# A change to a kernel

A Trainium2 kernel in raw Bass for eight cores. Each change is traced through the code before it is run; then its result is given, and at the end why.

## The inputs

From the reference program:

~~~python
kernel_name = 'mk_sandwich_d1_jaxref_1024_8283ee'
def setup_inputs(seed: int = 0):
    np.random.seed(seed)
    _w = jnp.asarray
    def _L0_attn_setup():
        import jax, jax.numpy as jnp
        import numpy as np
        D_MODEL = 1024
        N_HEADS = 16
        HEAD_DIM = 64
        WINDOW = 512
        ROPE_BASE = 10000.0
        def _rope_tables(L, hd, dtype):
            inv_freq = 1.0 / ROPE_BASE ** (jnp.arange(0, hd, 2, dtype=jnp.float32) / hd)
            freqs = jnp.arange(L, dtype=jnp.float32)[:, None] * inv_freq[None, :]
            cos = jnp.repeat(jnp.cos(freqs), 2, axis=-1).astype(dtype)
            sin = jnp.repeat(jnp.sin(freqs), 2, axis=-1).astype(dtype)
            return (cos, sin)
        def _rotate_half(x):
            x1 = x[..., ::2]
            x2 = x[..., 1::2]
            return jnp.stack((-x2, x1), axis=-1).reshape(x.shape)
        key = jax.random.key(seed)
        k1, k2, k3 = jax.random.split(key, 3)
        x = jax.random.normal(k1, (1, 4096, D_MODEL), jnp.float32)
        w_qkv = jax.random.normal(k2, (D_MODEL, 3 * D_MODEL), jnp.float32) * 0.02
        w_out = jax.random.normal(k3, (D_MODEL, D_MODEL), jnp.float32) * 0.02
        return {'x': x, 'w_qkv': w_qkv, 'w_out': w_out}
    _L0_attn_in = _L0_attn_setup()
    def _L0_ffn_setup():
        import jax, jax.numpy as jnp
        import numpy as np
        DIM = 1024
        def _reference_tuple_inner(x, W_r, W_k, W_v, mu_r, mu_k):
            B, T, C = x.shape
            x_prev = jnp.concatenate([jnp.zeros((B, 1, C), x.dtype), x[:, :-1, :]], axis=1)
            xr = mu_r * x + (1.0 - mu_r) * x_prev
            xk = mu_k * x + (1.0 - mu_k) * x_prev
            r = jax.nn.sigmoid(jnp.einsum('btc,dc->btd', xr, W_r))
            k = jnp.einsum('btc,dc->btd', xk, W_k)
            k_act = jnp.square(jax.nn.relu(k))
            out = r * jnp.einsum('btc,dc->btd', k_act, W_v)
            new_state = x[:, -1, :]
            return (out, new_state)
        key = jax.random.key(seed)
        ks = jax.random.split(key, 6)
        B, T, C = (8, 2048, DIM)
        x = jax.random.normal(ks[0], (B, T, C), dtype=jnp.float32)
        s = 1.0 / np.sqrt(C)
        W_r = jax.random.uniform(ks[1], (C, C), jnp.float32, -s, s)
        W_k = jax.random.uniform(ks[2], (C, C), jnp.float32, -s, s)
        W_v = jax.random.uniform(ks[3], (C, C), jnp.float32, -s, s)
        mu_r = jax.random.uniform(ks[4], (C,), jnp.float32)
        mu_k = jax.random.uniform(ks[5], (C,), jnp.float32)
        return {'x': x, 'W_r': W_r, 'W_k': W_k, 'W_v': W_v, 'mu_r': mu_r, 'mu_k': mu_k}
    _L0_ffn_in = _L0_ffn_setup()
    _d = {
        "L0_attn_x": _L0_attn_in["x"],
        "L0_attn_w_qkv": _L0_attn_in["w_qkv"],
        "L0_attn_w_out": _L0_attn_in["w_out"],
        "L0_ffn_W_r": _L0_ffn_in["W_r"],
        "L0_ffn_W_k": _L0_ffn_in["W_k"],
        "L0_ffn_W_v": _L0_ffn_in["W_v"],
        "L0_ffn_mu_r": _L0_ffn_in["mu_r"],
        "L0_ffn_mu_k": _L0_ffn_in["mu_k"],
    }
    _x0 = _d["L0_attn_x"]
    _d["L0_attn_x"] = jax.random.normal(jax.random.fold_in(jax.random.key(seed), 1), (4, 4096, 1024), dtype=_x0.dtype)
    del _x0
    return _d
~~~

## The kernel

This version passes the check below. Parts that the changes do not touch are left out, as marked.

~~~python
import numpy as np
import ml_dtypes
import concourse.bass as bass
import concourse.mybir as mybir
from concourse.bass_utils import run_bass_kernel_spmd
from contextlib import ExitStack
F32 = mybir.dt.float32
BF16 = mybir.dt.bfloat16
AF = mybir.ActivationFunctionType
ALU = mybir.AluOpType
AX = mybir.AxisListType
bfloat16 = ml_dtypes.bfloat16
D = 1024
NH = 16
HD = 64
EXT = 2560
NT = 20
QT0 = 3
NQ = NT - QT0
OUT_T = 2048
MASKV = -1e30
EPS = 1e-5
R = 6
XR = 5
RV = 6
PR = 4
TS = 16
SEMS = (
# ... lines 29 to 31 left out
    "mv1", "rstd1", "xln", "mm", "free0", "free1", "free2", "free3", "free4", "free5", "free6", "free7", "nat",
    "sc", "mx", "ex", "pt0", "pt1", "pt2", "pt3", "av", "oev",
    "mv2", "rstd2", "nb2", "t1n", "x2",
    "ld0", "ld1", "ld2", "ld3", "ld4", "mix0", "res0", "res1", "res2", "res3", "res4", "res5", "mv3", "rstd3", "xl2", "dif", "mix", "relu", "sig", "mv4", "rstd4", "nb4", "t2", "ob", "obv", "nbv", "store0", "store1", "store2", "store3", "store4", "store5",
)
MM_SLOT = {"x": -2, "k0": 1, "k1": 2, "q0": 3, "kt": 5, "q1": 6, "v0": 8, "qt": 9, "v1": 11, "ot": 40,
           "w0": 44, "w1": 47}
STEP_SLOT = {"xload": -17, "tabload": -21, "stats1": -8, "rstd1": -7, "norm1": -6, "stats2a": 46,
             "stats2b": 48, "rstd2": 48, "nb2": 49, "apply2": 51, "add2": 52, "spill": 54}
HEAD_SLOT = {
# ... lines 42 to 52 left out
KG = 27
QG = 37
V0_SLOT = {"0": 59, "1": 60, "2": 62, "3": 64}
S_OFF = 12
EX_LAG = 2
PT_LAG = 3
AV_LAG = 9
OEV_LAG = 10
# ... lines 61 to 64 left out
UNITS = [("fk", 0), ("fk", 1), ("fk", 2), ("fk", 3), ("fk", 4), ("fk", 5), ("fk", 6), ("fk", 7), ("fr", 0), ("fr", 1),
         ("fr", 2), ("fr", 3), ("fv", 0), ("fv", 1), ("fr", 4), ("fr", 5), ("fv", 2), ("fv", 3), ("fr", 6),
         ("fr", 7), ("fv", 4), ("fv", 5), ("fv", 6), ("fv", 7)]
EARLY_SLOT = {"stats3": 54, "rstd3": 56, "norm3": 58, "tx": 60}
MASK_OFF = 7
ITEM0 = {1: 320, 2: 345, 3: 369}
ITEM_STEP = {1: 3, 2: 2, 3: 3}
ITEM_SLOT = {"ld": -6, "stats3": -1, "rstd3": -1, "norm3": 1, "tx": 3}
MIX_START = {1: 337, 2: 358, 3: 382}
MIX_STEP = {1: 3, 2: 3, 3: 3}
DIF0 = 182
DIF_STEP = 16
POOL_STEP = 3
DIF_LEAD = 3
OUT_LAG = {"ff": 2, "rstd4": 2, "nb4": 3, "t2": 3, "ob": 5, "store": 12, "res": 0}
WF_SLOT = {"wfk": 305, "wfr": 316, "wfv": 327}
WF_STEP = 2
CAST0 = 80
CAST_STEP = 8
FULL_SLOT = 334
SPLIT = 640
HEAD_END = 59
N_FIRST = -30
def slot_table():
    table = {}
# ... lines 90 to 107 left out
        sup, o = divmod(i - 1, 4)
        for what, off in ITEM_SLOT.items():
            table[(what, ITEM0[sup] + ITEM_STEP[sup] * o + off)] = i
    for c in range(8):
        for sup in range(1, 4):
            n = MIX_START[sup] + MIX_STEP[sup] * c // 2
            table[("mix", n)] = 8 * sup + c
            table[("dif", n - DIF_LEAD)] = 8 * sup + c
        table[("dif", DIF0 + DIF_STEP * c)] = c
        for step in range(4):
            table[("pmix", DIF0 + DIF_STEP * c + POOL_STEP * (step + 1))] = 4 * c + step
    for sup in range(4):
# ... lines 120 to 138 left out
AT = slot_table()
N_LAST = max(max(n for what, n in AT), TS * (NT - 1) + S_OFF + 15 + max(AV_LAG, OEV_LAG)) + 1
def tile_at(n, what):
    return AT.get((what, n))
HEAD_USES = {}
MM_ORDER = ("x", "k0", "k1", "q0", "kt", "q1", "vc", "v0", "qt", "v1", "ot", "w0", "w1", "tx", "fk", "fr", "fv")
def mm_units():
    table, uses, open_uses, count = {}, {}, {}, 0
# ... lines 147 to 172 left out
MMI = mm_units()
def rope_units():
    table = {}
    for n in range(N_FIRST, N_LAST):
        for i, kind in enumerate(("k0", "k1", "q0", "q1")):
            t = tile_at(n, kind)
            if t is not None:
                table[(t, i)] = len(table)
    return table
ROPE = rope_units()
def mm_no(kind, t):
    return MMI[(kind, t)][0] + 1
def pair_no(t, p):
    return (t - QT0) * 8 + p
def head_at(n, lag):
    t, h = divmod(n - lag - S_OFF, TS)
    return (t, h) if QT0 <= t < NT else None
def head_no(t, h):
    return (t - QT0) * 16 + h
def group_no(t, g):
    return (t - QT0) * 2 + g
def rope_no(t, i):
    return ROPE[(t, i)]
def build_nc():
    nc = bass.Bass("TRN2", target_bir_lowering=False)
    d_x = nc.dram_tensor("x_ext", [EXT, D], F32, kind="ExternalInput").ap()
    d_wqkv = nc.dram_tensor("wqkv", [D, 3 * D], F32, kind="ExternalInput").ap()
    d_wout = nc.dram_tensor("wout", [D, D], F32, kind="ExternalInput").ap()
    d_wr = nc.dram_tensor("wr", [D, D], F32, kind="ExternalInput").ap()
    d_wk = nc.dram_tensor("wk", [D, D], F32, kind="ExternalInput").ap()
    d_wv = nc.dram_tensor("wv", [D, D], F32, kind="ExternalInput").ap()
    d_tabs = nc.dram_tensor("tabs", [128, EXT], F32, kind="ExternalInput").ap()
    d_mus = nc.dram_tensor("mus", [128, 16], F32, kind="ExternalInput").ap()
    d_consts = nc.dram_tensor("consts", [128, 8], F32, kind="ExternalInput").ap()
    d_ident = nc.dram_tensor("ident", [128, 128], BF16, kind="ExternalInput").ap()
    d_mq = nc.dram_tensor("mq", [128, 5 * 640], BF16, kind="ExternalInput").ap()
    d_out = nc.dram_tensor("out", [OUT_T, D], F32, kind="ExternalOutput").ap()
    d_wff = nc.dram_tensor("wff", [3, D, D], BF16, kind="Internal").ap()
    d_spill = nc.dram_tensor("x2spill", [NQ * 128, D], F32, kind="Internal").ap()
    es = ExitStack()
    S = {n: es.enter_context(nc.semaphore(n)) for n in SEMS}
# ... lines 214 to 220 left out
    with es:
        consts = es.enter_context(nc.sbuf_tensor("sb_consts", [128, 8], F32))
        mus = es.enter_context(nc.sbuf_tensor("sb_mus", [128, 16], F32))
        ident = es.enter_context(nc.sbuf_tensor("sb_ident", [128, 128], BF16))
        wbig = es.enter_context(nc.sbuf_tensor("wbig", [128, 24 * 1024], BF16))
        CE = consts[:, 2:3]
        CH = consts[:, 3:4]
        def wslice(base, c, lo, n):
            return wbig[:, base * 8192 + c * 1024 + lo:base * 8192 + c * 1024 + lo + n]
        with ExitStack() as p1:
            def sb(name, shape, dt):
                return p1.enter_context(nc.sbuf_tensor(name, shape, dt))
# ... lines 233 to 241 left out
            x2T = sb("x2T", [128, 2 * 8 * 520], BF16)
# ... lines 243 to 246 left out
            PT = sb("PT", [128, PR * 1280], BF16)
# ... lines 248 to 254 left out
            st1 = sb("st1", [128, 32], F32)
            st2 = sb("st2", [128, 32], F32)
            st3 = sb("st3", [128, 32], F32)
            st4 = sb("st4", [128, 32], F32)
            PS = p1.enter_context(nc.psum_tensor("PS", [128, 4096], F32))
# ... lines 260 to 272 left out
            xr_half = (xr0[:, 0:4096], PT[:, 0:4096])
            x2_home = (0, 0, 4160, 0)
            mixf = xl2a.ap().bitcast(F32)
            ffb = sneg[:, 0:2048]
            kTf = kT.ap().bitcast(F32)
            rb = qEO.ap().bitcast(F32)
            vf = v_nat.ap().bitcast(F32)
            def mm_col(kind, t):
                return MMI[(kind, t)][1] * 512
            def empty_sem(kind, t):
                return S["free%d" % MMI[(kind, t)][1]]
            def empty_cnt(kind, t):
                return MMI[(kind, t)][2] + 1
            def wait_bank(pe, kind, t):
                bank, uses = MMI[(kind, t)][1:]
                if uses > 0:
                    pe.wait_ge(S["free%d" % bank], uses)
                if bank < 4 and uses == HEAD_USES.get(bank, 0):
                    pe.wait_ge(S["mx"], NQ * 16)
            def wait_head(pe, bank):
                if HEAD_USES.get(bank, 0) > 0:
                    pe.wait_ge(S["free%d" % bank], HEAD_USES[bank])
            def xsem(t):
                return S[("x0", "x1", "x2r", "x3", "x4")[t % XR]]
            def ptsem(pr):
                return S["pt%d" % (pr % PR)]
            def tabsem(t):
                return S["tab%d" % (t % 4)]
            def spsem(t):
                return S["spA"] if t % 2 == 0 else S["spB"]
            def odd_even_cnt(t, first):
                return 16 * ((t - first) // 2 + 1)
            def x_tile(t):
                return xb[:, (t % XR) * 1024:(t % XR) * 1024 + 1024]
            def xlt_part(t, lo, n):
                if t < 2:
                    return t1h[:, t * 1024 + lo:t * 1024 + lo + n]
                if t < 4:
                    return (onat if t == 2 else oTs)[:, lo:lo + n]
                return xlt[:, (t % 2) * 1024 + lo:(t % 2) * 1024 + lo + n]
            def stat(tab, t, k, n):
                return tab[:, (t % 2) * 16 + k:(t % 2) * 16 + k + n]
# ... lines 315 to 328 left out
            def x2_tile(i):
                if i < 5:
                    return x_tile(i + QT0)
                if i < 9:
                    home = (tmpAB, tmpAB, xb, xb)[i - 5]
                    j = (i - 5) % 2
                else:
                    j = (i - 9) % 3 - 1
                    home = xb if j < 0 else tmpAB
                    j = 2 if j < 0 else j
                return home[:, j * 1024:(j + 1) * 1024]
            def xl2_part(i, lo, n):
                if i < 5:
                    return xl2a[:, lo:lo + n]
                return kqnat[:, (i % 2) * 1024 + lo:(i % 2) * 1024 + lo + n]
            def res_tile(g):
                return (kTf if g % 6 < 3 else vf)[:, (g % 3) * 1024:(g % 3) * 1024 + 1024]
            def stat2(tab, i, k, n):
                return tab[:, (i % 2) * 16 + k:(i % 2) * 16 + k + n]
            def spilled(eng, i):
                eng.wait_ge(spsem(i + QT0), odd_even_cnt(i + QT0, QT0))
            def sync_program(sync):
                for dst, src in ((consts, d_consts), (ident, d_ident), (mus, d_mus)):
                    sync.dma_start(out=dst[:], in_=src).then_inc(S["setup"], 16)
                for n in range(N_FIRST, N_LAST):
# ... lines 354 to 421 left out
                    g = tile_at(n, "res")
# ... lines 423 to 433 left out
                    if g is not None:
                        if g == 15:
                            sync.wait_ge(S["obv"], 1)
                            sync.dma_start(out=d_out[g * 128:(g + 1) * 128, 0:SPLIT],
                                           in_=res_tile(g)[:, 0:SPLIT]).then_inc(S["store3"], 16)
                        lo = SPLIT if g == 15 else 0
                        sync.wait_ge(S["ob"], g + 1)
                        sync.dma_start(out=d_out[g * 128:(g + 1) * 128, lo:1024], in_=res_tile(g)[:, lo:1024]).then_inc(
                            S["store%d" % (g % 6)], 16)
                for g in range(10, 16):
                    sync.wait_ge(S["store%d" % (g % 6)], 16 * (g // 6 + 1) + (16 if g == 15 else 0))
            def transposes(pe, kind, t, src, base):
                col = 2 * mm_col(kind, t)
                for c in range(8):
                    last = pe.transpose(PSb[:, col + c * 128:col + (c + 1) * 128],
                                        src[:, base + c * 128:base + (c + 1) * 128], ident[:])
                last.then_inc(S["mm"], 1)
            def product(pe, kind, t, base, lo):
                col = mm_col(kind, t)
                for c in range(8):
                    last = pe.matmul(PSf[:, col:col + 512], xlt_part(t, c * 128, 128),
                                     wslice(base, c, lo, 512), start=(c == 0), stop=(c == 7))
                last.then_inc(S["mm"], 1)
            def inputs(pe, t):
                wait_bank(pe, "x", t)
                pe.wait_ge(S["xln"], t + 1)
                transposes(pe, "x", t, xln, (t % 2) * 1024)
            def partial(pe, kind, t, base, lo, cc):
                col = mm_col(kind, t)
                for c in (2 * cc, 2 * cc + 1):
                    last = pe.matmul(PSf[:, col:col + 512], xlt_part(t, c * 128, 128),
                                     wslice(base, c, lo, 512), start=(c == 0), stop=(c == 7))
                if cc == 3:
                    last.then_inc(S["mm"], 1)
            def head_keys(pe):
                for cc in range(4):
                    pe.wait_ge(S["wk%d" % cc], 16)
                    for t in range(3):
                        if cc == 0:
                            wait_bank(pe, "k0", t)
                            wait_bank(pe, "k1", t)
                            pe.wait_ge(empty_sem("x", t), empty_cnt("x", t))
                        partial(pe, "k0", t, 1, 0, cc)
                        partial(pe, "k1", t, 1, 512, cc)
                    if cc == 1:
                        inputs(pe, 3)
            def head_queries(pe):
                for cc in range(4):
                    pe.wait_ge(S["wq%d" % cc], 16)
                    if cc == 0:
                        wait_bank(pe, "q0", QT0)
                        wait_bank(pe, "q1", QT0)
                    partial(pe, "q0", QT0, 0, 0, cc)
                    partial(pe, "q1", QT0, 0, 512, cc)
            def head_values(pe, cc):
                pe.wait_ge(S["wv%d" % cc], 16)
                if cc == 0:
                    wait_bank(pe, "v0", 0)
                    wait_bank(pe, "v1", 0)
                partial(pe, "v0", 0, 2, 0, cc)
                partial(pe, "v1", 0, 2, 512, cc)
# ... lines 495 to 498 left out
                    pe.wait_ge(empty_sem("qt", t), empty_cnt("qt", t))
# ... lines 500 to 532 left out
            def tensor_program(pe):
                pe.wait_ge(S["setup"], 48)
                for n in range(N_FIRST, N_LAST):
# ... lines 536 to 562 left out
                    t = tile_at(n, "q1")
# ... lines 564 to 573 left out
                    t = tile_at(n, "qt")
# ... lines 575 to 608 left out
                    i = tile_at(n, "tx")
# ... lines 610 to 618 left out
                    if u is not None:
# ... lines 620 to 622 left out
                        if u == 0:
                            pe.wait_ge(S["mix0"], 32)
                        elif j == 0:
                            pe.wait_ge(S["mix"], sup)
                        wait_bank(pe, "fk", u)
                        col = mm_col("fk", u)
                        for c in range(8):
                            last = pe.matmul(PSf[:, col:col + 512], wslice(1, c, j * 128, 128),
                                             xk_home[sup][:, c * 512:c * 512 + 512], start=(c == 0), stop=(c == 7))
                        last.then_inc(S["mm"], 1)
                    u = tile_at(n, "fr")
                    if u is not None:
                        sup, j = divmod(u, 8)
                        o, h = divmod(j, 2)
                        if u == 0:
                            pe.wait_ge(S["wfr"], 64)
                        wait_bank(pe, "fr", u)
                        col = mm_col("fr", u)
                        for c in range(8):
                            last = pe.matmul(PSf[:, col:col + 512],
# ... lines 643 to 691 left out
            def stats3(ve, i):
                if i < 5:
                    ve.wait_ge(S["x2"], i + 1)
                else:
                    ve.wait_ge(S["ld%d" % ((i - 5) % 5)], 16 * ((i - 5) // 5 + 1))
                ve.bn_stats(stat2(st3, i, 0, 6), x2_tile(i)[:, 0:512])
                ve.bn_stats(stat2(st3, i, 6, 6), x2_tile(i)[:, 512:1024])
                ve.drain()
                ve.bn_aggr(stat2(st3, i, 12, 2), stat2(st3, i, 0, 12)).then_inc(S["mv3"], 1)
            def norm3(ve, i):
                ve.wait_ge(S["rstd3"], i + 1)
                if 1 <= i < 5:
                    ve.wait_ge(S["mm"], mm_no("tx", i - 1))
                elif i >= 7:
                    ve.wait_ge(S["mm"], mm_no("tx", i - 2))
                elif i >= 5:
                    ve.wait_ge(S["mm"], mm_no("qt", NT - 1))
                ve.tensor_scalar(xl2_part(i, 0, 1024), x2_tile(i), stat2(st3, i, 12, 1),
                                 stat2(st3, i, 14, 1), ALU.subtract, ALU.mult).then_inc(S["xl2"], 1)
            def mix_chunk(ve, u):
                sup, c = divmod(u, 8)
                cur = x2_home[sup]
                if c == 0:
                    ve.wait_ge(empty_sem("tx", 4 + 4 * sup), empty_cnt("tx", 4 + 4 * sup))
                    if sup == 1:
                        ve.wait_ge(S["av"], NQ * 8)
                        for pr in range(NQ * 8 - PR, NQ * 8):
                            ve.wait_ge(ptsem(pr), 16 * (pr // PR + 1))
                    if sup >= 2:
                        ve.wait_ge(S["mm"], mm_no("fr", (sup - 2) * 8 + 7))
                d = xr_half[sup % 2][:, c * 512:(c + 1) * 512]
                xp = bass.AP(x2T, cur + c * 520 + 7, [[8320, 128], [1, 512]])
                ve.wait_ge(S["dif"], u + 1)
                ve.scalar_tensor_tensor(xk_home[sup][:, c * 512:(c + 1) * 512], d, mus[:, 8 + c:9 + c], xp,
                                        ALU.mult, ALU.add)
                last = ve.scalar_tensor_tensor(d, d, mus[:, c:c + 1], xp, ALU.mult, ALU.add)
                if c == 7:
                    last.then_inc(S["mix"], 1)
            def difference(gp, u):
                sup, c = divmod(u, 8)
                cur = x2_home[sup]
                if c == 0:
                    gp.wait_ge(empty_sem("tx", 4 + 4 * sup), empty_cnt("tx", 4 + 4 * sup))
                    if sup == 1:
                        gp.wait_ge(S["av"], NQ * 8)
                    if sup >= 2:
                        gp.wait_ge(S["mm"], mm_no("fr", (sup - 2) * 8 + 7))
                        gp.tensor_copy(bass.AP(x2T, cur + 7, [[8320, 128], [520, 8], [1, 1]]),
                                       bass.AP(x2T, x2_home[sup - 1] + 519, [[8320, 128], [520, 8], [1, 1]]))
                        gp.drain()
                gp.tensor_tensor(xr_half[sup % 2][:, c * 512:(c + 1) * 512],
                                 bass.AP(x2T, cur + c * 520 + 8, [[8320, 128], [1, 512]]),
                                 bass.AP(x2T, cur + c * 520 + 7, [[8320, 128], [1, 512]]),
                                 ALU.subtract).then_inc(S["dif"], 1)
            def pool_mix(gp, v):
                c, step = divmod(v, 4)
                d = xr_half[0][:, c * 512:(c + 1) * 512]
                xp = bass.AP(x2T, c * 520 + 7, [[8320, 128], [1, 512]])
                if step == 0:
                    gp.wait_ge(S["dif"], c + 1)
                    if c == 0:
                        gp.wait_ge(S["mm"], mm_no("tx", 4))
                if v > 0:
                    gp.wait_ge(S["mix0"], v)
                if step == 0:
                    gp.tensor_scalar(mixf[:], d, mus[:, 8 + c:9 + c], 1.0, ALU.mult, ALU.mult).then_inc(S["mix0"], 1)
                elif step == 1:
                    gp.tensor_tensor(xk_home[0][:, c * 512:(c + 1) * 512], mixf[:], xp,
                                     ALU.add).then_inc(S["mix0"], 1)
                elif step == 2:
                    gp.tensor_scalar(mixf[:], d, mus[:, c:c + 1], 1.0, ALU.mult, ALU.mult).then_inc(S["mix0"], 1)
                else:
                    gp.tensor_tensor(d, mixf[:], xp, ALU.add).then_inc(S["mix0"], 1)
                    if c == 7:
                        gp.wait_ge(S["mix0"], 32)
                        gp.tensor_copy(bass.AP(x2T, 7, [[8320, 128], [520, 8], [1, 1]]),
                                       bass.AP(x2T, 519, [[8320, 128], [520, 8], [1, 1]])).then_inc(S["mix0"], 1)
            def ff_out(ve, u):
                g, h = divmod(u, 2)
                col = mm_col("fv", u)
                ve.wait_ge(S["mm"], mm_no("fv", u))
                ve.wait_ge(S["sig"], u + 1)
                if u == 0:
                    ve.wait_ge(S["ex"], NQ * 16)
                if h == 0 and g >= 2:
                    ve.wait_ge(S["ob"], g - 1)
                fo = (g % 2) * 1024 + h * 512
                ve.tensor_tensor(ffb[:, fo:fo + 512], PSf[:, col:col + 512],
                                 rb[:, (u % 4) * 512:(u % 4) * 512 + 512], ALU.mult).then_inc(empty_sem("fv", u), 1)
                ve.drain()
                ve.bn_stats(stat2(st4, g, 6 * h, 6), ffb[:, fo:fo + 512])
                if h == 1:
                    ve.drain()
                    ve.bn_aggr(stat2(st4, g, 12, 2), stat2(st4, g, 0, 12)).then_inc(S["mv4"], 1)
            def vector_program(ve):
                for n in range(N_FIRST, N_LAST):
# ... lines 788 to 831 left out
                    if t is not None:
                        ve.wait_ge(empty_sem("w1", t), empty_cnt("w1", t))
                        ve.bn_stats(stat(st2, t, 6, 6), t1[:, 512:1024])
                        ve.drain()
                        ve.bn_aggr(stat(st2, t, 12, 2), stat(st2, t, 0, 12)).then_inc(S["mv2"], 1)
                    i = tile_at(n, "norm3")
                    if i is not None:
                        norm3(ve, i)
                    i = tile_at(n, "stats3")
                    if i is not None:
# ... lines 842 to 845 left out
                    g = tile_at(n, "nb4")
                    if g == 15:
# ... lines 848 to 851 left out
                        ve.tensor_scalar(left, left, stat2(st4, g, 12, 1), stat2(st4, g, 14, 1),
                                         ALU.subtract, ALU.mult)
                        ve.wait_ge(S["res3"], 16 * (g // 6 + 1))
                        ve.drain()
                        ve.tensor_tensor(res_tile(g)[:, 0:SPLIT], res_tile(g)[:, 0:SPLIT], left,
                                         ALU.add).then_inc(S["obv"], 1)
                    u = tile_at(n, "mix")
                    if u is not None:
                        mix_chunk(ve, u)
            def rstd_of(sc, tab, t, done):
                sc.activation(stat(tab, t, 14, 1), stat(tab, t, 13, 1), AF.Ln, bias=CE, scale=1.0)
                sc.drain()
                sc.activation(stat(tab, t, 14, 1), stat(tab, t, 14, 1), AF.Exp, bias=0.0, scale=CH).then_inc(S[done], 1)
# ... lines 865 to 880 left out
            def x2T_out(sc, i):
                col = 2 * mm_col("tx", i)
                sc.wait_ge(S["mm"], mm_no("tx", i))
                src = PSb[:, col:col + 1024].rearrange("p (c f) -> p c f", c=8)
                if i == 0:
                    dst = bass.AP(x2T, 7, [[8320, 128], [520, 8], [1, 1]])
                    src = src[:, :, 127:128]
                else:
                    sup, o = divmod(i - 1, 4)
                    if o == 0 and sup == 1:
                        sc.wait_ge(S["mix0"], 33)
                    if o == 0 and sup == 2:
                        sc.wait_ge(S["mm"], mm_no("fk", 7))
                    if o == 0 and sup == 3:
                        sc.wait_ge(S["mix"], 1)
                        sc.wait_ge(S["dif"], 17)
                    dst = bass.AP(x2T, x2_home[sup] + 8 + o * 128, [[8320, 128], [520, 8], [1, 128]])
                sc.activation(dst, src, AF.Copy).then_inc(empty_sem("tx", i), 1)
            def kact_out(sc, u):
                sup, j = divmod(u, 8)
                col = mm_col("fk", u)
                sc.wait_ge(S["mm"], mm_no("fk", u))
                sc.activation(PSf[:, col:col + 512], PSf[:, col:col + 512], AF.Relu).then_inc(S["relu"], 1)
                sc.wait_ge(S["relu"], u + 1)
                if sup > 0 and j == 0:
                    sc.wait_ge(S["mm"], mm_no("fv", sup * 8 - 1))
                sc.activation(kaT[:, j * 512:(j + 1) * 512], PSf[:, col:col + 512],
                              AF.Square).then_inc(empty_sem("fk", u), 1)
            def sig_out(sc, u):
                col = mm_col("fr", u)
                r = rb[:, (u % 4) * 512:(u % 4) * 512 + 512]
                sc.wait_ge(S["mm"], mm_no("fr", u))
                if u == 0:
                    sc.wait_ge(S["mx"], NQ * 16)
                if u >= 4:
                    sc.wait_ge(empty_sem("fv", u - 4), empty_cnt("fv", u - 4))
                sc.activation(r, PSf[:, col:col + 512], AF.Exp, bias=0.0, scale=-1.0).then_inc(empty_sem("fr", u), 1)
                sc.drain()
                sc.activation(r, r, AF.Ln, bias=1.0, scale=1.0)
                sc.drain()
                sc.activation(r, r, AF.Exp, bias=0.0, scale=-1.0).then_inc(S["sig"], 1)
            def scalar_program(sc):
                sc.wait_ge(S["setup"], 48)
                for n in range(N_FIRST, N_LAST):
# ... lines 925 to 950 left out
                    t = tile_at(n, "qt")
# ... lines 952 to 957 left out
                                      AF.Copy).then_inc(empty_sem("qt", t), 1)
# ... lines 959 to 963 left out
                    for h, kind in enumerate(("w0", "w1")):
                        t = tile_at(n, kind)
                        if t is not None:
                            col = mm_col(kind, t)
                            sc.wait_ge(S["mm"], mm_no(kind, t))
                            if t > QT0 and h == 0:
                                sc.wait_ge(S["x2"], t - QT0)
                            sc.activation(t1[:, h * 512:h * 512 + 512], PSf[:, col:col + 512],
                                          AF.Copy).then_inc(empty_sem(kind, t), 1)
                    u = tile_at(n, "fk")
                    if u is not None:
                        kact_out(sc, u)
                    u = tile_at(n, "fr")
                    if u is not None:
                        sig_out(sc, u)
                    i = tile_at(n, "tx")
                    if i is not None:
                        x2T_out(sc, i)
                    t = tile_at(n, "rstd1")
                    if t is not None:
                        sc.wait_ge(S["mv1"], t + 1)
                        rstd_of(sc, st1, t, "rstd1")
                    t = tile_at(n, "rstd2")
                    if t is not None:
                        sc.wait_ge(S["mv2"], t - QT0 + 1)
                        rstd_of(sc, st2, t, "rstd2")
                    t = tile_at(n, "apply2")
                    if t is not None:
                        sc.wait_ge(S["nb2"], t - QT0 + 1)
                        sc.activation(t1[:], t1[:], AF.Identity, bias=stat(st2, t, 15, 1),
                                      scale=stat(st2, t, 14, 1)).then_inc(S["t1n"], 1)
                    i = tile_at(n, "rstd3")
                    if i is not None:
                        sc.wait_ge(S["mv3"], i + 1)
                        rstd_of(sc, st3, i, "rstd3")
                    g = tile_at(n, "rstd4")
                    if g is not None:
                        sc.wait_ge(S["mv4"], g + 1)
                        rstd_of(sc, st4, g, "rstd4")
                    g = tile_at(n, "t2")
                    if g is not None:
                        fo = (g % 2) * 1024 + (SPLIT if g == 15 else 0)
                        end = (g % 2) * 1024 + 1024
                        if g == 15:
                            sc.wait_ge(S["nbv"], 1)
                        else:
                            sc.wait_ge(S["nb4"], g + 1)
                        sc.activation(ffb[:, fo:end], ffb[:, fo:end], AF.Identity,
                                      bias=stat2(st4, g, 15, 1), scale=stat2(st4, g, 14, 1)).then_inc(S["t2"], 1)
            def weight_load(gp, dst, src, sem, chunks=True):
                for c in range(4):
                    gp.dma_start(out=dst[:, 2 * c:2 * c + 2, :], in_=src[:, 2 * c:2 * c + 2, :]).then_inc(
                        S[sem + str(c) if chunks else sem], 16)
            def gpsimd_program(gp):
# ... lines 1018 to 1026 left out
                for n in range(N_FIRST, N_LAST):
                    for i, kind in ((0, "k0"), (1, "k1"), (2, "q0"), (3, "q1")):
                        t = tile_at(n, kind)
                        if t is not None:
# ... lines 1031 to 1034 left out
                            if i == 0 and t > 1:
                                gp.wait_ge(S["mm"], mm_no("kt", 0 if t == 2 else t - 1))
                            if i == 2:
                                gp.wait_ge(S["mm"], mm_no("qt", t - 1) if t > QT0 else mm_no("kt", 1))
                            gp.tensor_tensor(dst[:, (i % 2) * 512:(i % 2) * 512 + 512], tmpA[:, toff:toff + 512],
                                             tmpB[:, toff:toff + 512], ALU.add).then_inc(S["nat"], 1)
                    t = tile_at(n, "nb2")
                    if t is not None:
                        gp.wait_ge(S["rstd2"], t - QT0 + 1)
                        gp.tensor_scalar(stat(st2, t, 15, 1), stat(st2, t, 12, 1), stat(st2, t, 14, 1), -1.0,
                                         ALU.mult, ALU.mult).then_inc(S["nb2"], 1)
                    u = tile_at(n, "dif")
                    if u is not None:
                        difference(gp, u)
                    v = tile_at(n, "pmix")
                    if v is not None:
                        pool_mix(gp, v)
                    t = tile_at(n, "add2")
                    if t is not None:
                        gp.wait_ge(S["t1n"], t - QT0 + 1)
                        gp.tensor_tensor(x_tile(t), x_tile(t), t1[:], ALU.add).then_inc(S["x2"], 1)
                    i = tile_at(n, "cast")
# ... lines 1057 to 1059 left out
                                     in_=(d_wk, d_wr, d_wv)[m][r * 128:(r + 1) * 128, :]).then_inc(
                            S[("castk", "castr", "castv")[m]], 16)
                    g = tile_at(n, "nb4")
                    if g is not None and g < 15:
                        gp.wait_ge(S["rstd4"], g + 1)
                        gp.tensor_scalar(stat2(st4, g, 15, 1), stat2(st4, g, 12, 1), stat2(st4, g, 14, 1), -1.0,
                                         ALU.mult, ALU.mult).then_inc(S["nb4"], 1)
                    g = tile_at(n, "ob")
                    if g is not None:
                        lo = SPLIT if g == 15 else 0
                        fo = (g % 2) * 1024
                        gp.wait_ge(S["t2"], g + 1)
                        gp.wait_ge(S["res%d" % (g % 6)], 16 * (g // 6 + 1))
                        gp.tensor_tensor(res_tile(g)[:, lo:1024], res_tile(g)[:, lo:1024], ffb[:, fo + lo:fo + 1024],
                                         ALU.add).then_inc(S["ob"], 1)
            with nc.Block() as block:
                block.sync(sync_program)
                block.tensor(tensor_program)
# ... lines 1078 to 1101 left out
    mus = np.zeros((128, 16), np.float32)
# ... lines 1103 to 1106 left out
def _consts_for(half):
    consts = np.zeros((128, 8), np.float32)
    consts[:, 2] = EPS
    consts[:, 3] = -0.5
    return consts
def _tabs_for(pos):
    p = np.maximum(pos, 0).astype(np.float64)
    inv_freq = 1.0 / 10000.0 ** (np.arange(0, HD, 2, dtype=np.float64) / HD)
    fr = p[:, None] * inv_freq[None, :]
    cos = np.cos(fr)
    sin = np.sin(fr)
    t = np.zeros((EXT, 128), np.float32)
    t[:, 0:32] = cos
    t[:, 32:64] = cos
    t[:, 64:96] = -sin
    t[:, 96:128] = sin
    return t
def _tabs_sbufmajor(t):
    out = np.zeros((128, EXT), np.float32)
    for j in range(NT):
        out[:, j * 128:(j + 1) * 128] = t[j * 128:(j + 1) * 128, :]
    return out
def _mq_for(half):
    ii = np.arange(128)
    first = np.where(ii[None, :] >= ii[:, None] + 1, 0.0, MASKV).astype(np.float32)
    diag = np.where(ii[None, :] <= ii[:, None], 0.0, MASKV).astype(np.float32)
    out = np.zeros((128, 5, 640), np.float32)
    out[:, :, 0:128] = first[:, None, :]
    out[:, :, 512:640] = diag[:, None, :]
    if half == 0:
        for q in range(4):
            out[:, q, 0:(4 - q) * 128] = MASKV
    return out.reshape(128, 5 * 640).astype(bfloat16)
# ... lines 1140 to 1152 left out
    for core in range(8):
# ... lines 1154 to 1168 left out
    res = run_bass_kernel_spmd(nc, in_maps, core_ids=list(range(8)))
    out = np.zeros((4, 4096, D), np.float32)
    for core in range(8):
# ... lines 1172 to 1175 left out
~~~

## The check

Each version is built for the chip and then run in the instruction-level simulator with its race detector on. The run must end, and the outputs must be finite and agree with the reference within bounds. A version can fail by a data race, a semaphore race, a deadlock, NaN or inf, wrong values, a read of memory that it has not written, or a refusal by the build. The simulator fills memory that was never written with NaN and refuses most reads of bytes that still belong to an earlier tile.

## Change 1, to the kernel above

~~~diff
--- before.py
+++ after.py
@@ -32,7 +32,7 @@
     "mv1", "rstd1", "xln", "mm", "free0", "free1", "free2", "free3", "free4", "free5", "free6", "free7", "nat",
     "sc", "mx", "ex", "pt0", "pt1", "pt2", "pt3", "av", "oev",
     "mv2", "rstd2", "nb2", "t1n", "x2",
-    "ld0", "ld1", "ld2", "ld3", "ld4", "mix0", "res0", "res1", "res2", "res3", "res4", "res5", "mv3", "rstd3", "xl2", "dif", "mix", "relu", "sig", "mv4", "rstd4", "nb4", "t2", "ob", "obv", "nbv", "store0", "store1", "store2", "store3", "store4", "store5",
+    "ld0", "ld1", "ld2", "ld3", "ld4", "mix0", "res0", "res1", "res2", "res3", "res4", "res5", "mv3", "rstd3", "nb3", "mixr", "xl2", "dif", "mix", "relu", "mv4", "rstd4", "nb4", "t2", "ob", "obv", "nbv", "store0", "store1", "store2", "store3", "store4", "store5",
 )
 MM_SLOT = {"x": -2, "k0": 1, "k1": 2, "q0": 3, "kt": 5, "q1": 6, "v0": 8, "qt": 9, "v1": 11, "ot": 40,
            "w0": 44, "w1": 47}
@@ -76,6 +76,7 @@
 DIF_STEP = 16
 POOL_STEP = 3
 DIF_LEAD = 3
+RMIX_LAG = 3
 OUT_LAG = {"ff": 2, "rstd4": 2, "nb4": 3, "t2": 3, "ob": 5, "store": 12, "res": 0}
 WF_SLOT = {"wfk": 305, "wfr": 316, "wfv": 327}
 WF_STEP = 2
@@ -113,6 +114,7 @@
             n = MIX_START[sup] + MIX_STEP[sup] * c // 2
             table[("mix", n)] = 8 * sup + c
             table[("dif", n - DIF_LEAD)] = 8 * sup + c
+            table[("rmix", n + RMIX_LAG)] = 8 * sup + c
         table[("dif", DIF0 + DIF_STEP * c)] = c
         for step in range(4):
             table[("pmix", DIF0 + DIF_STEP * c + POOL_STEP * (step + 1))] = 4 * c + step
@@ -623,7 +625,7 @@
                         if u == 0:
                             pe.wait_ge(S["mix0"], 32)
                         elif j == 0:
-                            pe.wait_ge(S["mix"], sup)
+                            pe.wait_ge(S["mix"], 8 * sup)
                         wait_bank(pe, "fk", u)
                         col = mm_col("fk", u)
                         for c in range(8):
@@ -636,6 +638,8 @@
                         o, h = divmod(j, 2)
                         if u == 0:
                             pe.wait_ge(S["wfr"], 64)
+                        elif j == 0:
+                            pe.wait_ge(S["mixr"], 8 * sup)
                         wait_bank(pe, "fr", u)
                         col = mm_col("fr", u)
                         for c in range(8):
@@ -700,12 +704,8 @@
                 ve.bn_aggr(stat2(st3, i, 12, 2), stat2(st3, i, 0, 12)).then_inc(S["mv3"], 1)
             def norm3(ve, i):
                 ve.wait_ge(S["rstd3"], i + 1)
-                if 1 <= i < 5:
+                if i >= 1:
                     ve.wait_ge(S["mm"], mm_no("tx", i - 1))
-                elif i >= 7:
-                    ve.wait_ge(S["mm"], mm_no("tx", i - 2))
-                elif i >= 5:
-                    ve.wait_ge(S["mm"], mm_no("qt", NT - 1))
                 ve.tensor_scalar(xl2_part(i, 0, 1024), x2_tile(i), stat2(st3, i, 12, 1),
                                  stat2(st3, i, 14, 1), ALU.subtract, ALU.mult).then_inc(S["xl2"], 1)
             def mix_chunk(ve, u):
@@ -723,10 +723,16 @@
                 xp = bass.AP(x2T, cur + c * 520 + 7, [[8320, 128], [1, 512]])
                 ve.wait_ge(S["dif"], u + 1)
                 ve.scalar_tensor_tensor(xk_home[sup][:, c * 512:(c + 1) * 512], d, mus[:, 8 + c:9 + c], xp,
-                                        ALU.mult, ALU.add)
-                last = ve.scalar_tensor_tensor(d, d, mus[:, c:c + 1], xp, ALU.mult, ALU.add)
-                if c == 7:
-                    last.then_inc(S["mix"], 1)
+                                        ALU.mult, ALU.add).then_inc(S["mix"], 1)
+            def mix_receptance(gp, u):
+                sup, c = divmod(u, 8)
+                d = xr_half[sup % 2][:, c * 512:(c + 1) * 512]
+                xp = bass.AP(x2T, x2_home[sup] + c * 520 + 7, [[8320, 128], [1, 512]])
+                gp.drain()
+                gp.tensor_scalar(mixf[:], d, mus[:, c:c + 1], 1.0, ALU.mult, ALU.mult)
+                gp.drain()
+                gp.wait_ge(S["mix"], u - 7)
+                gp.tensor_tensor(d, mixf[:], xp, ALU.add).then_inc(S["mixr"], 1)
             def difference(gp, u):
                 sup, c = divmod(u, 8)
                 cur = x2_home[sup]
@@ -770,7 +776,7 @@
                 g, h = divmod(u, 2)
                 col = mm_col("fv", u)
                 ve.wait_ge(S["mm"], mm_no("fv", u))
-                ve.wait_ge(S["sig"], u + 1)
+                ve.wait_ge(empty_sem("fr", u), empty_cnt("fr", u))
                 if u == 0:
                     ve.wait_ge(S["ex"], NQ * 16)
                 if h == 0 and g >= 2:
@@ -835,7 +841,7 @@
                         ve.drain()
                         ve.bn_aggr(stat(st2, t, 12, 2), stat(st2, t, 0, 12)).then_inc(S["mv2"], 1)
                     i = tile_at(n, "norm3")
-                    if i is not None:
+                    if i is not None and i < 5:
                         norm3(ve, i)
                     i = tile_at(n, "stats3")
                     if i is not None:
@@ -892,7 +898,7 @@
                     if o == 0 and sup == 2:
                         sc.wait_ge(S["mm"], mm_no("fk", 7))
                     if o == 0 and sup == 3:
-                        sc.wait_ge(S["mix"], 1)
+                        sc.wait_ge(S["mixr"], 8)
                         sc.wait_ge(S["dif"], 17)
                     dst = bass.AP(x2T, x2_home[sup] + 8 + o * 128, [[8320, 128], [520, 8], [1, 128]])
                 sc.activation(dst, src, AF.Copy).then_inc(empty_sem("tx", i), 1)
@@ -914,11 +920,7 @@
                     sc.wait_ge(S["mx"], NQ * 16)
                 if u >= 4:
                     sc.wait_ge(empty_sem("fv", u - 4), empty_cnt("fv", u - 4))
-                sc.activation(r, PSf[:, col:col + 512], AF.Exp, bias=0.0, scale=-1.0).then_inc(empty_sem("fr", u), 1)
-                sc.drain()
-                sc.activation(r, r, AF.Ln, bias=1.0, scale=1.0)
-                sc.drain()
-                sc.activation(r, r, AF.Exp, bias=0.0, scale=-1.0).then_inc(S["sig"], 1)
+                sc.activation(r, PSf[:, col:col + 512], AF.Sigmoid).then_inc(empty_sem("fr", u), 1)
             def scalar_program(sc):
                 sc.wait_ge(S["setup"], 48)
                 for n in range(N_FIRST, N_LAST):
@@ -979,27 +981,21 @@
                     i = tile_at(n, "tx")
                     if i is not None:
                         x2T_out(sc, i)
+                    i = tile_at(n, "norm3")
+                    if i is not None and i >= 5:
+                        sc.wait_ge(S["nb3"], i - 4)
+                        sc.wait_ge(S["mm"], mm_no("tx", i - 2) if i >= 7 else mm_no("qt", NT - 1))
+                        sc.activation(xl2_part(i, 0, 1024), x2_tile(i), AF.Identity, bias=stat2(st3, i, 15, 1),
+                                      scale=stat2(st3, i, 14, 1)).then_inc(S["xl2"], 1)
                     t = tile_at(n, "rstd1")
-                    if t is not None:
+                    if t is not None and t < 5:
                         sc.wait_ge(S["mv1"], t + 1)
                         rstd_of(sc, st1, t, "rstd1")
-                    t = tile_at(n, "rstd2")
-                    if t is not None:
-                        sc.wait_ge(S["mv2"], t - QT0 + 1)
-                        rstd_of(sc, st2, t, "rstd2")
                     t = tile_at(n, "apply2")
                     if t is not None:
                         sc.wait_ge(S["nb2"], t - QT0 + 1)
                         sc.activation(t1[:], t1[:], AF.Identity, bias=stat(st2, t, 15, 1),
                                       scale=stat(st2, t, 14, 1)).then_inc(S["t1n"], 1)
-                    i = tile_at(n, "rstd3")
-                    if i is not None:
-                        sc.wait_ge(S["mv3"], i + 1)
-                        rstd_of(sc, st3, i, "rstd3")
-                    g = tile_at(n, "rstd4")
-                    if g is not None:
-                        sc.wait_ge(S["mv4"], g + 1)
-                        rstd_of(sc, st4, g, "rstd4")
                     g = tile_at(n, "t2")
                     if g is not None:
                         fo = (g % 2) * 1024 + (SPLIT if g == 15 else 0)
@@ -1010,6 +1006,14 @@
                             sc.wait_ge(S["nb4"], g + 1)
                         sc.activation(ffb[:, fo:end], ffb[:, fo:end], AF.Identity,
                                       bias=stat2(st4, g, 15, 1), scale=stat2(st4, g, 14, 1)).then_inc(S["t2"], 1)
+            def rstd_pool(gp, tab, done):
+                gp.tensor_scalar(tab[:, 14:15], tab[:, 13:14], EPS, 1.0, ALU.add, ALU.mult)
+                gp.drain()
+                gp.tensor_tensor(tab[:, 14:15], tab[:, 14:15], CH, ALU.pow).then_inc(S[done], 1)
+            def scaled_mean(gp, tab, done):
+                gp.drain()
+                gp.tensor_scalar(tab[:, 15:16], tab[:, 12:13], tab[:, 14:15], -1.0, ALU.mult, ALU.mult).then_inc(
+                    S[done], 1)
             def weight_load(gp, dst, src, sem, chunks=True):
                 for c in range(4):
                     gp.dma_start(out=dst[:, 2 * c:2 * c + 2, :], in_=src[:, 2 * c:2 * c + 2, :]).then_inc(
@@ -1038,14 +1042,27 @@
                                 gp.wait_ge(S["mm"], mm_no("qt", t - 1) if t > QT0 else mm_no("kt", 1))
                             gp.tensor_tensor(dst[:, (i % 2) * 512:(i % 2) * 512 + 512], tmpA[:, toff:toff + 512],
                                              tmpB[:, toff:toff + 512], ALU.add).then_inc(S["nat"], 1)
+                    t = tile_at(n, "rstd1")
+                    if t is not None and t >= 5:
+                        gp.wait_ge(S["mv1"], t + 1)
+                        rstd_pool(gp, stat(st1, t, 0, 16), "rstd1")
                     t = tile_at(n, "nb2")
                     if t is not None:
-                        gp.wait_ge(S["rstd2"], t - QT0 + 1)
-                        gp.tensor_scalar(stat(st2, t, 15, 1), stat(st2, t, 12, 1), stat(st2, t, 14, 1), -1.0,
-                                         ALU.mult, ALU.mult).then_inc(S["nb2"], 1)
+                        gp.wait_ge(S["mv2"], t - QT0 + 1)
+                        rstd_pool(gp, stat(st2, t, 0, 16), "rstd2")
+                        scaled_mean(gp, stat(st2, t, 0, 16), "nb2")
+                    i = tile_at(n, "rstd3")
+                    if i is not None:
+                        gp.wait_ge(S["mv3"], i + 1)
+                        rstd_pool(gp, stat2(st3, i, 0, 16), "rstd3")
+                        if i >= 5:
+                            scaled_mean(gp, stat2(st3, i, 0, 16), "nb3")
                     u = tile_at(n, "dif")
                     if u is not None:
                         difference(gp, u)
+                    u = tile_at(n, "rmix")
+                    if u is not None:
+                        mix_receptance(gp, u)
                     v = tile_at(n, "pmix")
                     if v is not None:
                         pool_mix(gp, v)
@@ -1060,10 +1077,11 @@
                                      in_=(d_wk, d_wr, d_wv)[m][r * 128:(r + 1) * 128, :]).then_inc(
                             S[("castk", "castr", "castv")[m]], 16)
                     g = tile_at(n, "nb4")
-                    if g is not None and g < 15:
-                        gp.wait_ge(S["rstd4"], g + 1)
-                        gp.tensor_scalar(stat2(st4, g, 15, 1), stat2(st4, g, 12, 1), stat2(st4, g, 14, 1), -1.0,
-                                         ALU.mult, ALU.mult).then_inc(S["nb4"], 1)
+                    if g is not None:
+                        gp.wait_ge(S["mv4"], g + 1)
+                        rstd_pool(gp, stat2(st4, g, 0, 16), "rstd4")
+                        if g < 15:
+                            scaled_mean(gp, stat2(st4, g, 0, 16), "nb4")
                     g = tile_at(n, "ob")
                     if g is not None:
                         lo = SPLIT if g == 15 else 0
~~~

### Trace

1. The hunks, in order.
- `SEMS`: adds `nb3`, `mixr`; drops `sig`.
- `RMIX_LAG = 3` and a `rmix` slot for u = 8..31.
- PE: first `fk` of a super-block waits `mix >= 8*sup`; first `fr` waits `mixr >= 8*sup`.
- `norm3`: on Vector the wait becomes `tx` i-1.
- `mix_chunk` makes only the xk half; new `mix_receptance` makes the xr half on GpSimd through `mixf`.
- `ff_out`: waits the `fr` bank semaphore, not `sig`.
- Vector runs `norm3` for i < 5 only; Scalar runs i >= 5 from `st3` columns 14 and 15.
- `x2T_out`, sup 3: waits `mixr >= 8`.
- `sig_out`: one `AF.Sigmoid`.
- rstd1 (t >= 5), rstd2, rstd3, rstd4 move to GpSimd through `rstd_pool`; `scaled_mean` makes column 15.

2. Mix counts. Each `mix_chunk` now adds 1: u = 8 gives 1, u = 15 gives 8, u = 31 gives 24. PE at sup 1 waits 8, at sup 3 waits 24. `gp.wait_ge(S["mix"], u - 7)` gives 1 for u = 8 and 24 for u = 31, so Vector has finished reading `d` before GpSimd overwrites it. `mixr` is 8 per super-block, matching `8 * sup`. These agree.

3. Is `mixf` or `d` touched unordered in `mix_receptance`? `d` is written by `difference`, on the same GpSimd queue, and `gp.drain()` stands before the `tensor_scalar` reads it. The same drain separates the previous trip's `tensor_tensor`, which reads `mixf`. The second drain covers the `mixf` write. `mixf` shares `xl2a`, whose last PE reader is `tx` 4; `pool_mix` waited for it on this queue. Safe.

4. Overwrites of `x2T` and xr. Sup 3 refills home 0, which sup 1 reads; `mixr >= 8` implies every sup-1 `mix` by the wait inside, and `dif >= 17` covers the boundary copy. `difference` for sup 2 waits `fr` 7 before refilling `xr_half[0]`. Both hold.

5. Sigmoid. `r` is now complete when the `fr` bank semaphore rises, and `ve.wait_ge(empty_sem("fr", u), empty_cnt("fr", u))` waits for exactly that. PE waits for earlier uses of a bank, so the count names the unit. The `fv` u-4 wait still guards the ring of four.

6. `rstd_pool` dependencies on GpSimd: column 14 is written, drained, then read by the pow; `scaled_mean` drains again. All operands are SBUF float32. The Trainium skill does not say whether pow is allowed on this engine, and no printed line refuses it.

7. Semaphores with two incrementers. `xl2`: Vector for 0..4, Scalar from 5. Scalar's first waits `nb3 >= 1`, which needs `mv3 >= 6`, raised by Vector's `stats3(5)` after its own `drain` and after `norm3(4)`. `rstd1`: GpSimd's t = 5 waits `mv1 >= 6`; whether Vector's `norm1(4)` precedes it is in left-out lines, though slots -8 and -6 with 16 per tile put it first. No doubt remains on `xl2`.

8. `st4` and `st2`. `st4` slot g%2 is reused by g+2; `ff_out` waits `ob >= g-1`, so `t2(g-2)`, the last reader of columns 14 and 15, has ended. `apply2` and the single `t1` buffer separate `st2` uses by two whole tiles.

9. `st3`, slot i%2. Before, Vector's `norm3(i)` waited `rstd3` and read columns 12 and 14; Vector then ran `stats3(i+2)`, and the rstd writer waited for `mv3` i+3. The column-14 rewrite was therefore behind the read. Now the reader is Scalar:
`sc.activation(xl2_part(i, 0, 1024), x2_tile(i), AF.Identity, bias=stat2(st3, i, 15, 1), scale=stat2(st3, i, 14, 1))`.
The next writer of column 14 is `rstd_pool(gp, stat2(st3, i, 0, 16), "rstd3")` for i+2, behind only `gp.wait_ge(S["mv3"], i + 1)`. `stats3` waits only for its `ld`, not for `xl2`. Does another chain order them?

10. Super-block 1, step 3. i = 5: norm3 slot 321, tx 323; stats3 and rstd3 of 7 at 325. i = 6: norm3 324, tx 326; rstd3 of 8 at 328. Heads of tile 19 still run (score slots 316 to 331). PE's `tx` must follow `xl2`, and later PE scores or weighted sums release Vector's head work in slots before `stats3(i+2)`. That indirect chain plausibly orders these two; the head lines are partly left out. i = 7 and 8 are covered: GpSimd's `dif` 8 at slot 334 waits the `tx` 8 evacuation, which Scalar issues after both.

11. Super-block 2, `ITEM_STEP` 2, base 345. i = 9: norm3 at 346, tx at 348. i = 11: stats3 and rstd3 at 345+4-1 = 348. The heads are over.
- GpSimd in 346..348 runs `mix_receptance`, whose `mix` wait names Vector chunks that wait on `dif`, not on Scalar's norm3.
- An `ob` there waits a `t2` two slots earlier; at 347 or before, that is Scalar slot 345 or before. An `ob` at 348 comes after rstd3 in the loop body.
- Vector's `ff_out` at 348 waits an `fv` two slots earlier, at 346, ahead of PE's `tx` 9 at 348.
- `ld` 11, slot 343, fills the second half of `tmpAB`, last held by i = 6, so its reuse concerns norm3 of 6, not of 9.

No printed wait takes Scalar's norm3(9) before GpSimd's write of column 14 for i = 11. i = 10 against 12 has the same shape: norm3 at 348, rstd3 at 350. Vector's stats2 of tile 19, if at 350, waits on `w0`, which Scalar handles ahead of norm3 in its slot.

12. `bn_aggr` of i+2 against GpSimd's reads of columns 12 and 13: for i = 9, `dif` 15 at slot 344 follows rstd3 there and Vector's mix at 347 waits for it, so that pair is covered. The Scalar read against the GpSimd write stays open.

13. Hangs: `nb3` is i-4, matching one increment per i >= 5; its producer sits two slots ahead of norm3. No cycle appears in the printed lines.

14. Weighing: the engines are independent and, as the Trainium skill's architecture page says, synchronize only through semaphores. Moving `norm3` to Scalar removed the Vector ordering that protected `st3`, and no `xl2` wait was added before columns 14 and 15 are rewritten. The forecast is a data race on `st3`, most clearly between i = 9 and i = 11; the remaining risk to it is an order hidden in left-out lines.

Verdict before the run: it fails with a data race (chance of passing: 27 in 100).

### Result

The version failed with a data race.

~~~text
RaceCondition: Single-core race (core 0)
WRITE(st3) without proper synchronization with prior op READ(st3) which is Activation instruction #500, but this WRITE is only synchronized with Activation instructions through #496.
Prior Instruction I-9512 : ACT Activation out=[dt.bfloat16@kqnat_set+1024:[[2048, 128], [1, 1024]]] in=[dt.float32@xb_set+2048:[[5120, 128], [1, 1024]], dt.float32@st3_set+31:[[32, 128], [1, 1]], dt.float32@st3_set+30:[[32, 128], [1, 1]], 0] func=ActivationFunctionType.Identity  update:S[xl2]++1
Current Instruction I-10371 :  PL TensorScalarPtr out=[dt.float32@st3_set+30:[[32, 128], [1, 1]]] in=[dt.float32@st3_set+29:[[32, 128], [1, 1]], 0.00001, 1] op0=AluOpType.add reverse0=False op1=AluOpType.mult reverse1=False apply_transpose=False is_tensor_scalar_addr=False is_scalar_tensor_tensor=False is_tensor_tensor_scan=False negate_second_output=False 
~~~

## Trying a fix

Step 11 found this. `xb_set+2048` and `kqnat_set+1024` identify Scalar's `norm3` of i = 9, reading `st3_set+30` and `+31`; `I-10371` is `rstd_pool` for i = 11. Waiting for `xl2` in `stats3` also protects columns 12 and 13 from `bn_aggr`; `mv3` carries that order to GpSimd.

~~~diff
--- before.py
+++ after.py
@@ -699,4 +699,6 @@
                 else:
                     ve.wait_ge(S["ld%d" % ((i - 5) % 5)], 16 * ((i - 5) // 5 + 1))
+                if i >= 7:
+                    ve.wait_ge(S["xl2"], i - 1)
                 ve.bn_stats(stat2(st3, i, 0, 6), x2_tile(i)[:, 0:512])
                 ve.bn_stats(stat2(st3, i, 6, 6), x2_tile(i)[:, 512:1024])
~~~

`norm3(i-2)` brings `xl2` to i-1, so the old slot's Scalar read and its GpSimd reads are over before `mv3` admits the rewrite. The producer sits two or more loop slots earlier: 346 against 348 for i = 11, so no cycle appears in printed lines. A deadlock through left-out unit slots, or another race hidden behind this one, is the remaining risk, and it is moderate. Chance of passing: 77 in 100.

The patched version passed the check.

The run confirms that the reported race is gone and that no other one or a deadlock shows; the patched version was not run on a chip. The patch cures the fault. It gives up overlap: Vector's two `bn_stats` now wait too, though they write columns 0 to 11, which Scalar does not read. The wait could stand before `bn_aggr`, or before `rstd_pool` on GpSimd for the reported pair alone.

## Why change 1 failed

The rule comes from the architecture page of the Trainium skill: engines synchronize only through semaphores. Before the change, Vector issued `norm3(9)` before `stats3(11)`, whose `mv3` released the rewrite. A chip could give wrong values where Scalar lags far enough, since item 9 could then read what item 11 wrote to column 14 (not run).

The trace in hindsight. The forecast was right. Steps 9 and 11 decided it, and step 11 named the reported pair. Step 14 names only the move of `norm3`; the move of rstd3 to GpSimd is equally needed, as step 9's quoted writer shows. The result settles the doubt about a hidden order for that pair, and step 6's doubt whether the build takes pow. Step 10 rested on partly hidden head lines ("plausibly orders"), step 7 on slots for hidden `norm1` lines. Step 12 checked only item 9 for Vector's write against GpSimd's reads; the patched version orders such pairs from items 5 and 7 on by the `xl2` wait in `stats3`.

To carry over. When a statistic's reader and its next writer are moved to different engines, check for each reused slot that the rewrite is ordered after the old read has finished: by the reader's own semaphore or that of a later compute instruction or drain on the reader's engine, directly or through a chain of waits across other engines. A wait on the producer of the new input, here `mv3`, says nothing of itself about an old reader on another engine.
